# A change to a kernel

A Trainium2 kernel in raw Bass. Each change is traced through the code before it is run; then its result is given, and at the end why.

## The inputs

The reference program's inputs, by name, type and shape:

~~~text
L0_attn_a_x: float32 [8, 512, 128]
L0_attn_a_W_in: float32 [128, 256]
L0_attn_a_b_in: float32 [256]
L0_attn_a_W_gate: float32 [128, 256]
L0_attn_a_b_gate: float32 [256]
L0_attn_a_conv_w: float32 [256, 1, 4]
L0_attn_a_conv_b: float32 [256]
L0_attn_a_A_log: float32 [256, 16]
L0_attn_a_D_skip: float32 [256]
L0_attn_a_W_delta: float32 [256, 256]
L0_attn_a_b_delta: float32 [256]
L0_attn_a_W_B: float32 [256, 16]
L0_attn_a_W_C: float32 [256, 16]
L0_attn_a_W_out: float32 [256, 128]
L0_attn_a_b_out: float32 [128]
L0_attn_b_w_qkv: float32 [128, 384]
L0_attn_b_b_qkv: float32 [384]
L0_attn_b_w_out: float32 [128, 128]
L0_attn_b_b_out: float32 [128]
L0_ffn_wg: float32 [8, 128]
L0_ffn_bg: float32 [8]
L0_ffn_Wgate: float32 [8, 512, 128]
L0_ffn_Wup: float32 [8, 512, 128]
L0_ffn_Wdown: float32 [8, 128, 512]
~~~

## The kernel

This version passes the check below. Parts that the changes do not touch are left out, as marked.

~~~python
import concourse.bass as bass
from concourse import mybir
from contextlib import ExitStack
def hybrid_layer_kernel(nc, x, w_in, b_in, w_gate, b_gate, conv_w, conv_b, a_log, d_skip, w_delta,
                        b_delta, w_b, w_c, ssm_w_out, ssm_b_out, w_qkv, b_qkv, att_w_out, att_b_out,
                        router_w, router_b, ffn_gate, ffn_up, ffn_down, att_consts, moe_consts, out, stages=None):
    fp32 = mybir.dt.float32
    bf16 = mybir.dt.bfloat16
    ALU = mybir.AluOpType
    ACT = mybir.ActivationFunctionType
    AX = mybir.AxisListType
    if stages is None:
        stages = ("ssm", "moe", "att", "moe")
    B, L, D = x.shape
    P = 128
    T = B * L // P
    TB = L // P
# ... lines 18 to 22 left out
    E = router_w.shape[0]
# ... lines 24 to 26 left out
    TH = T // 2
    NB = (2 * P * TH + E * (P - 1)) // P
# ... lines 29 to 35 stand in the diff
    DECAYS = 4
    NH = 16
    DH = D // NH
    G = 4
    R = NH // G
    STRIDE, WINDOW = 32, 64
    KS_N = L // STRIDE
    BAND = P + 2 * WINDOW
# ... lines 44 to 46 left out
    TR = len(TERMS_Q) * DH
    ctx = ExitStack()
    with ctx:
        def sb(name, shape, dt=fp32):
            return ctx.enter_context(nc.sbuf_tensor(name, shape, dt))
        def sem(name):
            return ctx.enter_context(nc.semaphore(name))
        ts, ds = bass.ts, bass.ds
        bank = [ctx.enter_context(nc.psum_tensor(f"bank{i}", [P, 512], fp32)) for i in range(2)]
        score = [ctx.enter_context(nc.psum_tensor(f"score{i}", [P, 4, BAND], fp32)) for i in range(2)]
        bank += [score[i // 2][:, 2 * (i % 2):2 * (i % 2) + 2, :].rearrange("p a b -> p (a b)") for i in range(4)]
        bank += [ctx.enter_context(nc.psum_tensor(f"bank{i}", [P, 512], fp32)) for i in range(6, 8)]
        X = sb("X", [P, T, D])
        xnT = sb("xnT", [P, T * P])
        ident = sb("ident", [P, P])
        ones_row = sb("ones_row", [1, P])
        stats = sb("stats", [P, T, 6])
        mv = sb("mv", [P, T, 2])
        std = sb("std", [P, T])
        rstd = sb("rstd", [P, T])
        eps_col = sb("eps_col", [P, 1])
        zeros = sb("zeros", [P, D])
        xn = sb("xn", [P, 2, TB, D])
# ... lines 70 to 76 left out
        def tmp(name, shape, dt=fp32):
            return scr.enter_context(nc.sbuf_tensor(name, shape, dt))
# ... lines 79 to 115 left out
        decay = [[wd_sb[:, J * q + j, :, :].rearrange("p c d -> p (c d)") for j in range(J)] for q in range(DECAYS)]
        bank_y = [bank[4], bank[5]]
# ... lines 118 to 145 stand in the diff
        hid = tmp("hid", [P, 2, HID])
        hidT = tmp("hidT", [P, 2, HC, P])
        y_sb = tmp("y_sb", [P, 2, D])
# ... lines 149 to 156 stand in the diff
            at += n
        before, ones_sq, keep, thresholds, counting, fall, ones_e = mc_parts
# ... lines 159 to 161 left out
        wqkv_sb = tmp("wqkv_sb", [P, 3 * D])
        wo_sb = tmp("wo_sb", [P, G, D])
        bo_row = tmp("bo_row", [1, D])
# ... lines 165 to 171 stand in the diff
        qk_p = tmp("qk_p", [P, 2, 3, L], bf16)
        qs = tmp("qs", [P, 2, NH // 2, L], bf16)
        ks = tmp("ks", [P, 2, NH // 2, L], bf16)
        va = tmp("va", [P, 2, TB, NH, 32])
        vs_ = tmp("vs_", [P, 2, G, 32])
# ... lines 177 to 184 stand in the diff
        ots = tmp("ots", [P, 2, L])
        otn = tmp("otn", [P, G, L])
        rden = tmp("rden", [P, L])
        scr.close()
# ... lines 189 to 195 stand in the diff
        s_x = [sem(f"s_x{c}") for c in range(4)]
        s_cst = sem("s_cst")
        s_lnst = sem("s_lnst")
        s_var = sem("s_var")
        s_std = sem("s_std")
        s_rstd = sem("s_rstd")
        s_xn = sem("s_xn")
        s_xt = sem("s_xt")
        s_xnT = sem("s_xnT")
# ... lines 205 to 230 left out
        s_lg = sem("s_lg")
        s_rt = sem("s_rt")
# ... lines 233 to 243 stand in the diff
        s_xgT = sem("s_xgT")
        s_g = sem("s_g")
# ... lines 246 to 257 left out
        a_w = sem("a_w")
        a_cst = sem("a_cst")
# ... lines 260 to 263 left out
        a_sa = sem("a_sa")
        a_sp = sem("a_sp")
# ... lines 266 to 276 left out
        a_ma = sem("a_ma")
        a_mp = sem("a_mp")
# ... lines 279 to 284 left out
        a_ot = sem("a_ot")
        a_dn = sem("a_dn")
# ... lines 287 to 289 left out
        a_res = sem("a_res")
        block = ctx.enter_context(nc.Block())
        @block.sync
        def _(sp):
# ... lines 294 to 327 left out
            def moe_blocks(m, c):
# ... lines 329 to 344 left out
                for j in range(NB - 3, NB):
                    store(j, j % 2)
            def moe(k):
                m = stages[:k].count("moe")
                if k and stages[k - 1] == "ssm":
# ... lines 350 to 357 stand in the diff
            def attention(k):
                if k:
# ... lines 360 to 370 stand in the diff
                for dst, src in loads:
                    sp.dma_start(dst, src).then_inc(a_w, 16)
                sp.wait_ge(a_cst, 1)
                for r in range(R):
                    sp.dma_start(wo_sb[32 * r:32 * r + DH, :, :],
                                 att_w_out.rearrange("(g r d) n -> r d g n", g=G, r=R)[r]).then_inc(a_wo, 16)
# ... lines 377 to 418 left out
        def _(pool):
# ... lines 420 to 476 left out
            def moe(m):
                for c in range(2):
                    q = 2 * m + c
                    pool.wait_ge(s_row, q + 1)
                    pool.wait_ge(s_z, 32)
                    for t in range(TH):
# ... lines 483 to 489 stand in the diff
                        pool.wait_ge(s_ys[p], 16 * OF_PARITY[p] * (q + 1))
                    for t in range(TH):
                        for k in range(2):
                            nc.gpsimd.indirect_dma_start(
                                yg[c][:, k, t, :], None, sorted_y[c],
                                bass.IndirectOffsetOnAxis(ap=row[:, c, k, t:t + 1], axis=0)).then_inc(s_yg[t // TB], 16)
            if "moe" in stages and stages[0] != "att":
                moe(0)
            if "att" in stages:
                def att_split(b, p):
                    pool.wait_ge(a_sa, 2 * b + 1)
                    nc.gpsimd.tensor_tensor(qk_r[:, :, :], qk_f[:, :, :], qk_p[:, :, 0, :], ALU.subtract).then_inc(a_sp, 1)
                    pool.wait_ge(a_sa, 2 * b + 2)
                    pool.wait_ge(a_sp, 2 * b + 1)
# ... lines 504 to 513 stand in the diff
                att_next(0, 0)
# ... lines 515 to 518 left out
                if stages[-1] == "moe":
# ... lines 520 to 541 stand in the diff
                if k in (0, 1):
                    nc.scalar.activation(xz[:, p, k, PAD:], ps[:, :], ACT.Identity,
                                         bias=b_in_sb[:, k:k + 1]).then_inc(s_unita, 1)
                elif k in (2, 3):
                    if k == 2 and not (isinstance(b, int) and b == 0):
                        act.wait_ge(s_silu, b)
                    nc.scalar.activation(lin[:, k - 2, :], ps[:, :], ACT.Identity,
                                         bias=b_gate_sb[:, k - 2:k - 1]).then_inc(s_unita, 1)
                elif k in (4, 5):
                    nc.scalar.activation(lin[:, J + k - 4, :], ps[:, :], ACT.Identity,
                                         bias=conv_b_sb[:, k - 4:k - 3]).then_inc(s_unita, 1)
# ... lines 553 to 640 left out
            def att_split(b, p):
# ... lines 642 to 646 left out
                nc.scalar.activation(qk_p[:, :, 1, :], qk_r[:, :, :], ACT.Copy).then_inc(a_sa, 1)
            def att_xt(b, p):
                if not (isinstance(b, int) and b < 2):
                    act.wait_ge(a_v, b - 1)
                act.wait_ge(s_xnT, B * stages.index("att") + b + 1)
                nc.scalar.activation(xt[:, p, :], xnT[:, ts(b, L)], ACT.Copy).then_inc(a_xt, 1)
            def att_split_max(b, p, k):
# ... lines 654 to 671 stand in the diff
                        if not (isinstance(b, int) and b == 0 and g < 2):
                            act.wait_ge(a_pv, NH * b + R * (g - 1))
                        nc.scalar.activation(pts[:, g % 2, :], bank[1][:, :], ACT.Exp).then_inc(a_ef, 1)
                    act.wait_ge(a_t, NH * b + h_ + 1)
                    if not (isinstance(b, int) and b == 0 and h_ < 2):
                        act.wait_ge(a_pv, NH * b + h_ - 1)
                    nc.scalar.activation(pt[:, h_ % 2, WINDOW:TB * BAND - WINDOW],
                                         score[h_ % 2][:, :, :].rearrange("p a b -> p (a b)")[:, WINDOW:TB * BAND - WINDOW],
                                         ACT.Exp).then_inc(a_e, 1)
                    if h_ >= R + 1 and (h_ - R - 1) % R == 0:
# ... lines 682 to 688 stand in the diff
                    act.wait_ge(s_aneg, 1)
# ... lines 690 to 698 left out
                elif stage == "moe":
                    for c in range(2):
                        moe_blocks(stages[:k].count("moe"), c)
                else:
# ... lines 703 to 710 stand in the diff
                        if more:
                            att_split(b + 2, p)
                    att_step(0, 0, 0)
                    with act.Fori(0, (B - 4) // 2) as i:
# ... lines 715 to 757 stand in the diff
                    if not (isinstance(b, int) and b == 0):
                        pe.wait_ge(s_unita, 9 * b - 1)
                elif k == 1:
                    if not (isinstance(b, int) and b == 0):
                        pe.wait_ge(s_unita, 9 * b)
                elif k == 7:
# ... lines 764 to 901 left out
            def att_project(b, p):
# ... lines 903 to 907 left out
                for c in range(2):
                    mm = nc.tensor.matmul(bank[6 + c][:, :], wqkv_sb[:, ts(c, D)], xt[:, p, :], start=True, stop=True)
                mm.then_inc(a_qk, 1)
                if not (isinstance(b, int) and b == 0):
                    pe.wait_ge(a_mx, NH * b)
                for t in range(TB):
                    nc.tensor.matmul(bank[2][:, ts(t, P)], xt[:, p, ts(t, P)], wqkv_sb[:, 2 * D:], start=True, stop=True,
                                     skip_group_check=True)
                wv = wqkv_sb[:, 2 * D:].rearrange("p (g r d) -> p r g d", g=G, r=R)
                for r in range(R):
# ... lines 918 to 924 stand in the diff
                else:
                    pe.wait_ge(a_ef, G * b)
                    pe.wait_ge(a_rd, G * b - 1)
                for z in range(2):
                    for qt in range(TB):
                        for m in range(NH // 2):
                            mm = nc.tensor.matmul(bank[z][:, ds(P * qt + KS_N * m, KS_N)],
                                                  qs[64 * z:64 * z + TR, p, m, ts(qt, P)],
                                                  ks[64 * z:64 * z + TR, p, m, 0:L:STRIDE], start=True, stop=True,
# ... lines 934 to 939 stand in the diff
                        if u_ >= 2:
                            pe.wait_ge(a_mx, NH * b + u_ - 1)
                        elif not (isinstance(b, int) and b == 0):
                            pe.wait_ge(a_e, NH * b)
                        sc = score[u_ % 2]
                        for c in range(2):
                            nc.tensor.matmul(sc[:, 2 * c:2 * c + 2, :], identb[:, :],
                                             band_q[:, None, :].to_broadcast([P, 2, BAND]), start=True, stop=False,
                                             skip_group_check=True)
                        for r in range(R):
                            z, m = r // 2, 2 * g + r % 2
                            k0 = P * qt - WINDOW
                            mm = nc.tensor.matmul(sc[:, r, lo:hi], qs[64 * z:64 * z + TR, p, m, ts(qt, P)],
                                                  ks[64 * z:64 * z + TR, p, m, k0 + lo:k0 + hi], start=False, stop=True,
                                                  skip_group_check=True)
                        mm.then_inc(a_s, 1)
            def att_max(b, p):
                pe.wait_ge(a_mn, b + 1)
# ... lines 958 to 964 stand in the diff
                        pe.wait_ge(a_va, b + 1 if last else b + 2)
                    else:
                        pe.wait_ge(a_ef, G * b + g)
                    nc.tensor.matmul(bank[1][:, :], identb[:, :], far_k, start=True, stop=False, skip_group_check=True)
                    for r in range(R):
                        h_ = R * g + r
                        at = 64 * (h_ % 2)
                        mm = nc.tensor.matmul(bank[1][32 * r:32 * r + KS_N, :], ks[at:at + TM, p, h_ // 2, 0:L:STRIDE],
                                              qs[at:at + TM, p, h_ // 2, :], start=False, stop=True, skip_group_check=True)
                    mm.then_inc(a_tf, 1)
                def near(h_):
# ... lines 976 to 980 left out
                    for c in range(2):
                        nc.tensor.matmul(sc[:, 2 * c:2 * c + 2, :], identb[:, :],
                                         band_k[:, None, :].to_broadcast([P, 2, BAND]), start=True, stop=False,
                                         skip_group_check=True)
                    at = 64 * (h_ % 2)
                    for kt in range(TB):
                        lo, hi = reach[kt]
                        q0 = P * kt - WINDOW
                        mm = nc.tensor.matmul(sc[:, kt, lo:hi], ks[at:at + TM, p, h_ // 2, ts(kt, P)],
                                              qs[at:at + TM, p, h_ // 2, q0 + lo:q0 + hi], start=False, stop=True,
                                              skip_group_check=True)
                    mm.then_inc(a_t, 1)
                def sums(h_):
# ... lines 994 to 999 stand in the diff
                    pe.wait_ge(a_e, NH * b + h_ + 1)
                    for kt in range(TB):
                        lo, hi = reach[kt]
                        q0 = P * kt - WINDOW
                        nc.tensor.matmul(acc[ts(r, 32), q0 + lo:q0 + hi], va[:, p, kt, h_, :],
                                         pt[:, h_ % 2, BAND * kt + lo:BAND * kt + hi], start=(kt == 0), stop=False,
                                         skip_group_check=True)
                    nc.tensor.matmul(acc[ts(r, 32), :], vs_[ts(r, 32), p, g, :], pts[ts(r, 32), g % 2, :],
                                     start=False, stop=True, skip_group_check=True).then_inc(a_pv, 1)
                pe.wait_ge(a_ml[p], 96 * (k + 1))
                for h_ in range(NH):
                    if h_ % R == 0:
                        far(h_ // R)
# ... lines 1013 to 1018 stand in the diff
            def att_spread(b, g, last):
                pe.wait_ge(a_ot, G * b + g + 1)
                if g == 0 and isinstance(b, int) and b == 0:
                    pe.wait_ge(a_ma, 1)
                elif g == 0:
                    pe.wait_ge(a_res, b)
                elif g == G - 1 and not last:
# ... lines 1026 to 1032 stand in the diff
                    nc.tensor.matmul(bank[0][:, ts(t, P)], ones_row[:, :], bo_row[:, :], start=True, stop=False,
                                     skip_group_check=True)
                    for g in range(G):
# ... lines 1036 to 1051 stand in the diff
                    pe.wait_ge(s_diag, J * KC)
                    pe.wait_ge(s_cst, 6)
# ... lines 1054 to 1063 left out
                else:
                    pe.wait_ge(a_wo, 16 * R)
                    pe.wait_ge(s_cst, 7)
                    pe.wait_ge(s_xnT, B * (k + 1))
                    att_scores(0, 0, 0)
                    att_max(0, 0)
                    att_project(1, 1)
                    att_step(0, 0, 0)
                    with pe.Fori(0, (B - 4) // 2) as i:
# ... lines 1073 to 1114 stand in the diff
                if not (isinstance(b, int) and b < 2):
                    dve.wait_ge(s_da, 2 * NS * (b - 1))
                vec.scalar_tensor_tensor(out=dt[:, p, :, :], in0=pre_dt[:, :, :], scalar=0.0, in1=soft[:, :, :],
                                         op0=ALU.max, op1=ALU.add).then_inc(s_dt, 1)
# ... lines 1119 to 1167 left out
            def moe_route(m, c):
                q = 2 * m + c
                n = [ROUTE_STEPS * q]
                def then(ins):
                    n[0] += 1
                    ins.then_inc(s_rt, 1)
                    dve.wait_ge(s_rt, n[0])
                big = lambda a: a[:, :, None].to_broadcast([P, TH, E])
# ... lines 1176 to 1224 stand in the diff
                for r in range(DIGITS - 2, -1, -1):
                    then(vec.scalar_tensor_tensor(out=word[:, :], in0=word[:, :], scalar=float(E), in1=digit(r),
                                                  op0=ALU.mult, op1=ALU.add))
                vec.tensor_copy(expert[:, c, :], word[:, :]).then_inc(s_row, 1)
# ... lines 1229 to 1315 left out
            def att_normalise(b, g):
                dve.wait_ge(a_dn, G * b + g + 1)
                if not (isinstance(b, int) and b == 0 and g == 0):
                    dve.wait_ge(a_on, G * b + g)
                vec.reciprocal(rden[:, :], bank[0][:, :]).then_inc(a_rd, 1)
                dve.wait_ge(a_rd, G * b + g + 1)
                vec.tensor_tensor(otn[:, g, :], ots[:, g % 2, :], rden[:, :], ALU.mult).then_inc(a_on, 1)
            def att_residual(b):
# ... lines 1324 to 1332 stand in the diff
                    att_inputs(b + 2, p)
                att_residual(b)
            def att_begin():
                if stages[0] != "att":
                    for p in range(2):
                        dve.wait_ge(s_ys[p], 16 * OF_PARITY[p] * 2)
                vec.memset(wo_sb[:, :, :], 0.0).then_inc(a_cst, 1)
                vec.memset(va[:, :, :, :, :], 0.0).then_inc(a_cst, 1)
                vec.memset(vs_[:, :, :, :], 0.0).then_inc(a_cst, 1)
                vec.memset(ks[:, :, :, :], 1.0).then_inc(a_cst, 1)
                dve.wait_ge(a_cst, 4)
# ... lines 1344 to 1351 stand in the diff
                layer_norm(k, 0)
                if stages[k] == "att":
                    att_begin()
            begin(0)
            for k, stage in enumerate(stages):
                layer_norm(k, 1)
# ... lines 1358 to 1373 left out
                elif stage == "moe":
# ... lines 1375 to 1378 left out
                    moe_finish(stages[:k].count("moe"))
                else:
                    att_maxima(0)
                    att_inputs(1, 1)
                    att_step(0, 0)
                    with dve.Fori(0, (B - 4) // 2) as i:
# ... lines 1385 to 1396 stand in the diff
        "L0_attn_b_w_qkv", "L0_attn_b_b_qkv", "L0_attn_b_w_out", "L0_attn_b_b_out", "L0_ffn_wg", "L0_ffn_bg",
        "L0_ffn_Wgate", "L0_ffn_Wup", "L0_ffn_Wdown"]
def kernel(**inputs):
# ... lines 1400 to 1422 left out
    args.append(nc.dram_tensor("att_consts", consts.shape, _mybir.dt.float32, kind="ExternalInput").ap())
# ... lines 1424 to 1428 left out
    args.append(nc.dram_tensor("moe_consts", routing.shape, _mybir.dt.float32, kind="ExternalInput").ap())
# ... lines 1430 to 1434 left out
~~~

## The check

Each version is built for the chip and then run in the instruction-level simulator with its race detector on. The run must end, and the outputs must be finite and agree with the reference within bounds. A version can fail by a data race, a semaphore race, a deadlock, NaN or inf, wrong values, a read of memory that it has not written, or a refusal by the build. The simulator fills memory that was never written with NaN and refuses most reads of bytes that still belong to an earlier tile. The race detector takes semaphore waits and drains, with what follows from them, as order. Queue order serves between TensorE's matmuls and transposes, except in the row-tile case below; on another engine it does not order a compute instruction's write after an earlier compute instruction's read, whatever the distance. It also counts as data races, when nothing orders them, two engines on one PSUM bank and 32-partition quadrant, reads included; two matmuls from different row tiles of one tiling mode into one bank and quadrant; and two Pool instructions in which different Q7 cores both read or both write the same 16 partitions, the cores being counted from each operand's start partition. A wait on an engine's compute instruction covers its earlier compute instructions. Most reads of SBUF or PSUM bytes last written under another tensor's name are refused, padding included.

## Change 1, to the kernel above

~~~diff
--- before.py
+++ after.py
@@ -29,7 +29,8 @@
     ROUTE_STEPS = 34
     DIGITS = 5
     WORDS = (NB - 3) // (DIGITS - 1) + 1
-    BESIDE = 7600
+    BESIDE = 12008
+    ABOVE = 512
     OF_PARITY = ((NB + 1) // 2, NB // 2)
     ROWS_B = 4
     LEAD = 4
@@ -118,28 +119,7 @@
         bank_pre = [bank[6], bank[7]]
         scr.close()
         scr = ExitStack()
-        xna = tmp("xna", [P, T, D])
-        logits = tmp("logits", [P, TH, E])
-        lrank = tmp("lrank", [P, TH, E])
-        rest = tmp("rest", [P, TH, E])
-        one1 = tmp("one1", [P, TH, E])
-        one2 = tmp("one2", [P, TH, E])
-        both = tmp("both", [P, TH, E])
-        top = tmp("top", [P, 6, TH])
-        tot = tmp("tot", [P, E, TH])
-        upto = tmp("upto", [P, E, TH])
-        over = tmp("over", [P, E, TH])
-        n_blocks = tmp("n_blocks", [P, E])
-        ends = tmp("ends", [P, E])
-        starts = tmp("starts", [P, E])
-        place = tmp("place", [P, E, TH])
-        placed = tmp("placed", [P, 2, TH, E])
-        row_f = tmp("row_f", [P, 2, TH])
-        ended = tmp("ended", [1, NB, E])
-        expert_f = tmp("expert_f", [1, 2 + NB])
-        word = tmp("word", [1, WORDS])
-        expert = tmp("expert", [1, 2, WORDS], mybir.dt.int32)
-        mc = tmp("mc", [P, 2 * P + E * TH + TH + NB + E + E])
+        xna_late = tmp("xna_late", [P, TH, D])
         xg = tmp("xg", [P, 2, D])
         xgT = tmp("xgT", [P, 2, P])
         sg = tmp("sg", [P, 2, HID])
@@ -149,8 +129,30 @@
         yg = [tmp("yg0", [P, 2, TH, D])]
         beside = tmp("beside", [P, BESIDE])
         yg.append(tmp("yg1", [P, 2, TH, D]))
+        above = tmp("above", [P, ABOVE])
         pick_w = tmp("pick_w", [P, 2, 2, TH])
         row = tmp("row", [P, 2, 2, TH], mybir.dt.uint32)
+        xna = [tmp("xna_early", [P, TH, D]), xna_late]
+        ones3 = tmp("ones3", [P, 3, TH, E])
+        one1, one2, lrank = (ones3[:, i, :, :] for i in range(3))
+        over = lrank.rearrange("p t e -> p (t e)").rearrange("p (e t) -> p e t", e=E)
+        ended = ones3[0:1, :, :, :].rearrange("p a t e -> p (a t e)")[:, 0:NB * E].rearrange("p (n e) -> p n e", e=E)
+        placed = tmp("placed", [P, 2, TH, E])
+        logits, both = placed[:, 0, :, :], placed[:, 1, :, :]
+        rest = tmp("rest", [P, TH, E])
+        place = rest[:, :, :].rearrange("p t e -> p (t e)").rearrange("p (e t) -> p e t", e=E)
+        top = tmp("top", [P, 6, TH])
+        counts = tmp("counts", [P, 2, TH * E])
+        tot = tmp("tot", [P, E, TH])
+        upto = tmp("upto", [P, E, TH])
+        n_blocks = tmp("n_blocks", [P, E])
+        ends = tmp("ends", [P, E])
+        starts = tmp("starts", [P, E])
+        row_f = tmp("row_f", [P, 2, TH])
+        expert_f = tmp("expert_f", [1, 2 + NB])
+        word = tmp("word", [1, WORDS])
+        expert = tmp("expert", [1, 2, WORDS], mybir.dt.int32)
+        mc = tmp("mc", [P, 2 * P + E * TH + TH + NB + E + E])
         mc_parts, at = [], 0
         for n in (P, P, E * TH, TH, NB, E, E):
             mc_parts.append(mc[:, at:at + n])
@@ -165,7 +167,7 @@
         bqk_sb = tmp("bqk_sb", [P, 2])
         bv_all = tmp("bv_all", [P, NH, DH])
         bv_str = tmp("bv_str", [P, G, DH])
-        consts_f = tmp("consts_f", [P, 2 * BAND + L + P])
+        den_pick = tmp("den_pick", [P, P])
         consts_b = tmp("consts_b", [P, 2 * BAND + L], bf16)
         qk_f = tmp("qk_f", [P, 2, L])
         qk_r = tmp("qk_r", [P, 2, L])
@@ -177,8 +179,7 @@
         mxw = tmp("mxw", [P, TB, 2, NH // 2])
         mxs = tmp("mxs", [P, TB, 2, NH // 2])
         mxn = tmp("mxn", [P, TB, 2, NH // 2])
-        m_f = tmp("m_f", [NH, L])
-        m_r = tmp("m_r", [NH, L])
+        m_f, m_r = qk_r[0:NH, 0, :], qk_r[0:NH, 1, :]
         m_p = tmp("m_p", [NH, 3, L], bf16)
         pt = tmp("pt", [P, 2, TB * BAND])
         pts = tmp("pts", [P, 2, L])
@@ -189,7 +190,7 @@
         band_q = consts_b[:, 0:BAND]
         band_k = consts_b[:, BAND:2 * BAND]
         far_k = consts_b[:, 2 * BAND:]
-        den_pick = consts_f[:, 2 * BAND + L:]
+        consts_f = pt[:, :, :].rearrange("p a b -> p (a b)")[:, 0:2 * BAND + L]
         sorted_x = [nc.dram_tensor(f"sorted_x{c}", (NB * P, D), fp32).ap() for c in range(2)]
         sorted_y = [nc.dram_tensor(f"sorted_y{c}", (NB * P, D), fp32).ap() for c in range(2)]
         qk_dram = nc.dram_tensor("qk_parts", (2, 2, 3, P, L), bf16).ap()
@@ -233,11 +234,11 @@
         s_df = sem("s_df")
         s_re = sem("s_re")
         s_both = sem("s_both")
+        s_cnt = sem("s_cnt")
         s_pr = sem("s_pr")
         s_row = sem("s_row")
         s_mc = sem("s_mc")
         s_z = sem("s_z")
-        s_xna = sem("s_xna")
         s_sc = [sem(f"s_sc{c}") for c in range(2)]
         s_xl = [sem(f"s_xl{p}") for p in range(2)]
         s_tx = sem("s_tx")
@@ -350,8 +351,9 @@
                     sp.wait_ge(s_res, B)
                 elif k:
                     sp.wait_ge(a_res, B)
-                sp.dma_start(mc[:, :], moe_consts).then_inc(s_mc, 16)
                 if m == 0:
+                    if not (k and stages[k - 1] == "att"):
+                        sp.dma_start(mc[:, :], moe_consts).then_inc(s_mc, 16)
                     sp.dma_start(wd_sb[:, :, :, :], ffn_down).then_inc(s_wd, 16)
                 for c in range(2):
                     moe_blocks(m, c)
@@ -360,11 +362,13 @@
                     for p in range(2):
                         sp.wait_ge(s_ys[p], 16 * OF_PARITY[p] * 2)
                 sp.wait_ge(s_cst, 7)
+                if "moe" not in stages[:k]:
+                    sp.dma_start(mc[:, :], moe_consts).then_inc(s_mc, 16)
                 bv = b_qkv[2 * D:]
                 loads = [(wqkv_sb[:, :], w_qkv), (bo_row[:, :], att_b_out.rearrange("(a n) -> a n", a=1)),
                          (bqk_sb[:, :], b_qkv[0:2 * D].rearrange("(c p) -> p c", p=P)),
                          (bv_all[:, :, :], bv.rearrange("(a h d) -> a h d", a=1, h=NH).to_broadcast([P, NH, DH])),
-                         (consts_f[:, :], att_consts)]
+                         (consts_f, att_consts[:, 0:2 * BAND + L]), (den_pick[:, :], att_consts[:, 2 * BAND + L:])]
                 for r in range(R):
                     loads.append((bv_str[ts(r, 32), :, :],
                                   bv.rearrange("(g r d) -> r g d", g=G, r=R)[r:r + 1].to_broadcast([32, G, DH])))
@@ -483,7 +487,7 @@
                         for k in range(2):
                             nc.gpsimd.indirect_dma_start(
                                 sorted_x[c], bass.IndirectOffsetOnAxis(ap=row[:, c, k, t:t + 1], axis=0),
-                                xna[:, TH * c + t, :], None).then_inc(s_sc[c], 16)
+                                xna[c][:, t, :], None).then_inc(s_sc[c], 16)
                 for c in range(2):
                     q = 2 * m + c
                     for p in range(2):
@@ -504,10 +508,10 @@
                     nc.gpsimd.tensor_tensor(qk_p[:, :, 2, :], qk_r[:, :, :], qk_p[:, :, 1, :], ALU.subtract).then_inc(a_sp, 1)
                 def att_split_max(b, p):
                     pool.wait_ge(a_ma, 3 * b + 2)
-                    nc.gpsimd.tensor_tensor(m_r[:, :], m_f[:, :], m_p[:, 0, :], ALU.subtract).then_inc(a_mp, 1)
+                    nc.gpsimd.tensor_tensor(m_r, m_f, m_p[:, 0, :], ALU.subtract).then_inc(a_mp, 1)
                     pool.wait_ge(a_ma, 3 * b + 3)
                     pool.wait_ge(a_mp, 2 * b + 1)
-                    nc.gpsimd.tensor_tensor(m_p[:, 2, :], m_r[:, :], m_p[:, 1, :], ALU.subtract).then_inc(a_mp, 1)
+                    nc.gpsimd.tensor_tensor(m_p[:, 2, :], m_r, m_p[:, 1, :], ALU.subtract).then_inc(a_mp, 1)
                 def att_next(b, p):
                     att_split(b, p)
                     att_split_max(b, p)
@@ -520,22 +524,30 @@
                     moe(stages.count("moe") - 1)
         @block.scalar
         def _(act):
-            def layer_norm(k):
-                for c in range(2):
-                    act.wait_ge(s_var, 2 * k + c + 1)
-                    if k == 0 and c == 0:
-                        act.wait_ge(s_cst, 2 if stages[0] == "ssm" else 7)
-                    nc.scalar.activation(std[:, ts(c, TH)], mv[:, ts(c, TH), 1], ACT.Sqrt, bias=eps_col[:, :]).then_inc(s_std, 1)
-                    for b in range(c * B // 2, (c + 1) * B // 2):
-                        act.wait_ge(s_xt, B * k + b + 1)
-                        nc.scalar.activation(xnT[:, ts(b, L)], bank[b % 2][:, :], ACT.Copy).then_inc(s_xnT, 1)
-                    if stages[k] == "moe":
-                        q = 2 * stages[:k].count("moe") + c
-                        act.wait_ge(s_df, q + 1)
-                        nc.scalar.activation(top[:, 3, :], top[:, 2, :], ACT.Exp).then_inc(s_re, 1)
-                    elif stages[k] == "att" and c == 0:
+            def deviations(k, c):
+                act.wait_ge(s_var, 2 * k + c + 1)
+                if k == 0 and c == 0:
+                    act.wait_ge(s_cst, 2 if stages[0] == "ssm" else 7)
+                nc.scalar.activation(std[:, ts(c, TH)], mv[:, ts(c, TH), 1], ACT.Sqrt, bias=eps_col[:, :]).then_inc(s_std, 1)
+            def transposed(k, c, first_bank):
+                for b in range(c * B // 2, (c + 1) * B // 2):
+                    act.wait_ge(s_xt, B * k + b + 1)
+                    nc.scalar.activation(xnT[:, ts(b, L)], bank[first_bank + b % 2][:, :], ACT.Copy).then_inc(s_xnT, 1)
+            def moe_exp(m, c):
+                act.wait_ge(s_df, 2 * m + c + 1)
+                nc.scalar.activation(top[:, 3, :], top[:, 2, :], ACT.Exp).then_inc(s_re, 1)
+            def layer_norm(k, c):
+                deviations(k, c)
+                transposed(k, c, 0)
+                if stages[k] == "moe":
+                    moe_exp(stages[:k].count("moe"), c)
+            def layer_norms(k):
+                if not (k and stages[k - 1] == "att"):
+                    layer_norm(k, 0)
+                    if stages[k] == "att":
                         att_xt(0, 0)
                         att_split(0, 0)
+                layer_norm(k, 1)
             def ssm_read(b, p, k):
                 act.wait_ge(s_unit, 9 * b + k + 1)
                 ps = bank_pre[(k + (k > 5)) % 2]
@@ -654,18 +666,20 @@
                 act.wait_ge(a_mt, b + 1)
                 if not (isinstance(b, int) and b == 0):
                     act.wait_ge(a_ml[1 - p], 96 * (k + p))
-                nc.scalar.activation(m_f[:, :], bank[0][0:NH, :], ACT.Copy).then_inc(a_ma, 1)
+                nc.scalar.activation(m_f, bank[0][0:NH, :], ACT.Copy).then_inc(a_ma, 1)
                 act.wait_ge(a_ma, 3 * b + 1)
-                nc.scalar.activation(m_p[:, 0, :], m_f[:, :], ACT.Copy).then_inc(a_ma, 1)
+                nc.scalar.activation(m_p[:, 0, :], m_f, ACT.Copy).then_inc(a_ma, 1)
                 act.wait_ge(a_mp, 2 * b + 1)
-                nc.scalar.activation(m_p[:, 1, :], m_r[:, :], ACT.Copy).then_inc(a_ma, 1)
-            def att_exps(b, p):
+                nc.scalar.activation(m_p[:, 1, :], m_r, ACT.Copy).then_inc(a_ma, 1)
+            def att_exps(b, p, at_head=None):
                 def sums(g):
                     act.wait_ge(a_pv, NH * b + R * (g + 1))
                     if not (isinstance(b, int) and b == 0 and g < 2):
                         act.wait_ge(a_on, G * b + g - 1)
                     nc.scalar.activation(ots[:, g % 2, :], bank[6 + g % 2][:, :], ACT.Copy).then_inc(a_ot, 1)
                 for h_ in range(NH):
+                    if at_head and h_ in at_head:
+                        at_head[h_]()
                     g = h_ // R
                     if h_ % R == 0:
                         act.wait_ge(a_tf, G * b + g + 1)
@@ -682,7 +696,7 @@
                         sums((h_ - R - 1) // R)
                 sums(G - 1)
             for k, stage in enumerate(stages):
-                layer_norm(k)
+                layer_norms(k)
                 if stage == "ssm":
                     act.wait_ge(s_w, 16 * 18)
                     nc.scalar.activation(a_exp[:, :, :], a_log_sb[:, :, :], ACT.Exp).then_inc(s_aneg, 1)
@@ -703,8 +717,10 @@
                     att_xt(1, 1)
                     att_split_max(0, 0, 0)
                     att_split(1, 1)
-                    def att_step(b, p, i, more=True):
-                        att_exps(b, p)
+                    def att_step(b, p, i, more=True, at_head=None):
+                        att_exps(b, p, at_head)
+                        if at_head:
+                            transposed(k + 1, 0, 6)
                         if more:
                             att_xt(b + 2, p)
                         att_split_max(b + 1, 1 - p, i)
@@ -715,43 +731,52 @@
                         att_step(2 * i + 1, 1, i + 1)
                         att_step(2 * i + 2, 0, i + 1)
                     att_step(B - 3, 1, B // 2 - 1)
-                    att_step(B - 2, 0, B // 2 - 1, False)
-                    att_exps(B - 1, 1)
+                    follow = k + 1 < len(stages)
+                    att_step(B - 2, 0, B // 2 - 1, False, {10: lambda: deviations(k + 1, 0)} if follow else None)
+                    att_exps(B - 1, 1, {3: lambda: moe_exp(stages[:k].count("moe"), 0)} if follow else None)
         @block.tensor
         def _(pe):
-            def layer_norm(k):
-                if k == 0:
+            def transposes(k, c, first_bank):
+                moe = stages[k] == "moe"
+                if k == 0 and c == 0:
                     pe.wait_ge(s_cst, 3)
-                moe = stages[k] == "moe"
-                for b in range(B):
+                for b in range(c * B // 2, (c + 1) * B // 2):
                     p = b % 2
                     pe.wait_ge(s_xn, B * k + b + 1)
                     if B * k + b >= 2:
                         pe.wait_ge(s_xnT, B * k + b - 1)
                     for t in range(TB):
-                        src = xna[:, TB * b + t, :] if moe else xn[:, p, t, :]
-                        mm = nc.tensor.transpose(bank[p][:, ts(t, P)], src, ident[:, :])
+                        src = xna[c][:, (TB * b + t) % TH, :] if moe else xn[:, p, t, :]
+                        mm = nc.tensor.transpose(bank[first_bank + p][:, ts(t, P)], src, ident[:, :])
                     mm.then_inc(s_xt, 1)
-                    if moe and b % (B // 2) == B // 2 - 1:
-                        moe_route(k, 2 * b // B)
-                    elif stages[k] == "att" and b == B // 2 - 1:
-                        pe.wait_ge(a_w, 16 * 9)
+            def layer_norms(k):
+                moe = stages[k] == "moe"
+                for c in range(2):
+                    if c == 0 and k and stages[k - 1] == "att":
+                        continue
+                    transposes(k, c, 0)
+                    if moe:
+                        moe_logits(k, c)
+                        moe_counts(k, c)
+                    elif stages[k] == "att" and c == 0:
+                        pe.wait_ge(a_w, 16 * 10)
                         pe.wait_ge(a_cst, 10)
                         att_project(0, 0)
-            def moe_route(k, c):
+            def moe_logits(k, c):
                 m = stages[:k].count("moe")
                 pe.wait_ge(s_xnT, B * k + (c + 1) * B // 2)
                 pe.wait_ge(s_wf, 16 * 4)
                 if c:
-                    pe.wait_ge(s_row, 2 * m + c)
+                    pe.wait_ge(s_cnt, 2 * m + c)
                 for t in range(TH):
                     mm = nc.tensor.matmul(bank[7][:, ts(t, E)], xnT[:, ts(TH * c + t, P)], rw_sb[:, :], start=True,
                                           stop=True, skip_group_check=True)
                 mm.then_inc(s_lg, 1)
-                pe.wait_ge(s_both, 2 * m + c + 1)
-                flat = both[:, :, :].rearrange("p t e -> p (t e)")
-                nc.tensor.matmul(bank[6][:, 0:TH * E], ones_sq, flat, start=True, stop=True, skip_group_check=True)
-                nc.tensor.matmul(bank[6][:, TH * E:2 * TH * E], before, flat, start=True, stop=True,
+            def moe_counts(k, c):
+                pe.wait_ge(s_both, 2 * stages[:k].count("moe") + c + 1)
+                flat = both.rearrange("p t e -> p (t e)")
+                nc.tensor.matmul(bank[7][:, TH * E:2 * TH * E], ones_sq, flat, start=True, stop=True, skip_group_check=True)
+                nc.tensor.matmul(bank[7][:, 2 * TH * E:3 * TH * E], before, flat, start=True, stop=True,
                                  skip_group_check=True).then_inc(s_pr, 1)
             def ssm_unit(b, p, k, part=None):
                 if k == 0:
@@ -918,7 +943,7 @@
                     mm = nc.tensor.matmul(bank[4][32 * r:32 * r + KS_N, 0:G * DH], xt[:, p, 0:L:STRIDE], wv[:, r, :, :],
                                           start=True, stop=True)
                 mm.then_inc(a_v, 1)
-            def att_scores(b, p, k):
+            def att_scores(b, p, k, between=None):
                 pe.wait_ge(a_ld[p], 384 * (k + 1))
                 if isinstance(b, int) and b == 0:
                     pe.wait_ge(a_va, 1)
@@ -934,6 +959,8 @@
                                                   skip_group_check=True)
                     mm.then_inc(a_ss, 1)
                 for qt in range(TB):
+                    if between and qt == 1:
+                        between()
                     lo, hi = reach[qt]
                     for g in range(G):
                         u_ = G * qt + g
@@ -958,7 +985,7 @@
                 for qt in range(TB):
                     mm = nc.tensor.transpose(bank[0][0:NH, ts(qt, P)], mxn[:, qt, :, :].rearrange("p z m -> p (z m)"), ident[:, :])
                 mm.then_inc(a_mt, 1)
-            def att_heads(b, p, k, last):
+            def att_heads(b, p, k, last, counts=None):
                 TM = TR + 3
                 def far(g):
                     if g == 0:
@@ -994,6 +1021,8 @@
                     g, r = h_ // R, h_ % R
                     acc = bank[6 + g % 2]
                     if r == 0:
+                        if counts and g == 1:
+                            pe.wait_ge(s_cnt, 2 * stages[:counts].count("moe") + 1)
                         pe.wait_ge(a_ef, G * b + g + 1)
                         if not (isinstance(b, int) and b == 0 and g < 2):
                             pe.wait_ge(a_ot, G * b + g - 1)
@@ -1013,6 +1042,8 @@
                     near(h_)
                     if h_:
                         sums(h_ - 1)
+                    if counts and h_ == 3:
+                        moe_counts(counts, 0)
                     if h_ >= R + 2 and (h_ - R - 2) % R == 0:
                         att_spread(b, (h_ - R - 2) // R, last)
                 sums(NH - 1)
@@ -1026,7 +1057,7 @@
                     pe.wait_ge(a_ma, 3 * (b + 1) + 1)
                 else:
                     pe.wait_ge(a_rd, G * b + g)
-                nc.tensor.matmul(bank[0][:, :], den_pick, ots[:, g % 2, :], start=True, stop=True).then_inc(a_dn, 1)
+                nc.tensor.matmul(bank[0][:, :], den_pick[:, :], ots[:, g % 2, :], start=True, stop=True).then_inc(a_dn, 1)
             def att_out(b):
                 pe.wait_ge(a_on, G * (b + 1))
                 for t in range(TB):
@@ -1036,16 +1067,16 @@
                         mm = nc.tensor.matmul(bank[0][:, ts(t, P)], otn[:, g, ts(t, P)], wo_sb[:, g, :], start=False,
                                               stop=(g == G - 1), skip_group_check=True)
                 mm.then_inc(a_op, 1)
-            def att_step(b, p, k, project=True):
+            def att_step(b, p, k, project=True, between=None):
                 att_heads(b, p, k, False)
-                att_scores(b + 1, 1 - p, k + p)
+                att_scores(b + 1, 1 - p, k + p, between)
                 att_max(b + 1, 1 - p)
                 att_spread(b, G - 1, False)
                 if project:
                     att_project(b + 2, p)
                 att_out(b)
             for k, stage in enumerate(stages):
-                layer_norm(k)
+                layer_norms(k)
                 if stage == "ssm":
                     pe.wait_ge(s_xnT, B * (k + 1))
                     pe.wait_ge(s_w, 16 * 18)
@@ -1073,42 +1104,53 @@
                         att_step(2 * i + 1, 1, i)
                         att_step(2 * i + 2, 0, i + 1)
                     att_step(B - 3, 1, B // 2 - 2)
-                    att_step(B - 2, 0, B // 2 - 1, False)
-                    att_heads(B - 1, 1, B // 2 - 1, True)
+                    follow = k + 1 < len(stages)
+                    def next_first_half():
+                        pe.wait_ge(a_ot, G * (B - 1))
+                        transposes(k + 1, 0, 6)
+                        moe_logits(k + 1, 0)
+                    att_step(B - 2, 0, B // 2 - 1, False, next_first_half if follow else None)
+                    att_heads(B - 1, 1, B // 2 - 1, True, k + 1 if follow else None)
                     att_spread(B - 1, G - 1, True)
                     att_out(B - 1)
         @block.vector
         def _(dve):
             vec = nc.vector
-            def layer_norm(k, c):
-                moe = stages[k] == "moe"
+            def statistics(k, c):
                 if k and stages[k - 1] == "ssm":
                     dve.wait_ge(s_res, B)
                 elif k and stages[k - 1] == "moe":
                     dve.wait_ge(s_ad, T * stages[:k].count("moe") - (TH if c == 0 else 0))
                 elif k:
-                    dve.wait_ge(a_res, B)
+                    dve.wait_ge(a_res, B // 2 * (c + 1))
                 for t in range(TH * c, TH * (c + 1)):
                     if k == 0 and t % (T // 4) == 0:
                         dve.wait_ge(s_x[4 * t // T], 16)
                     vec.bn_stats(stats[:, t, :], X[:, t, :]).then_inc(s_lnst, 1)
+            def variances(k, c):
                 dve.wait_ge(s_lnst, T * k + TH * (c + 1))
                 for t in range(TH * c, TH * (c + 1)):
                     vs = vec.bn_aggr(mv[:, t, :], stats[:, t, :])
                 vs.then_inc(s_var, 1)
+            def normalise(k, c):
+                moe = stages[k] == "moe"
                 dve.wait_ge(s_std, 2 * k + c + 1)
                 vec.reciprocal(rstd[:, ts(c, TH)], std[:, ts(c, TH)]).then_inc(s_rstd, 1)
                 dve.wait_ge(s_rstd, 2 * k + c + 1)
                 for b in range(c * B // 2, (c + 1) * B // 2):
-                    if B * k + b >= 2:
+                    if B * k + b >= 2 and not moe:
                         dve.wait_ge(s_xt, B * k + b - 1)
                     for t in range(TB):
                         g = b * TB + t
-                        dst = xna[:, g, :] if moe else xn[:, b % 2, t, :]
+                        dst = xna[c][:, g % TH, :] if moe else xn[:, b % 2, t, :]
                         vs = vec.tensor_scalar(dst, X[:, g, :], mv[:, g, 0:1], rstd[:, g:g + 1],
                                                ALU.subtract, ALU.mult)
                     vs.then_inc(s_xn, 1)
-                if moe:
+            def layer_norm(k, c):
+                statistics(k, c)
+                variances(k, c)
+                normalise(k, c)
+                if stages[k] == "moe":
                     moe_route(stages[:k].count("moe"), c)
             def ssm_dt(b, p):
                 dve.wait_ge(s_soft, 3 * b + 3)
@@ -1176,49 +1218,51 @@
                 fallb = fall[:, None, :].to_broadcast([P, TH, E])
                 tile_first = lambda a: a.rearrange("p e t -> p t e")
                 expert_first = lambda a: a.rearrange("p (t e) -> p e t", e=E)
-                dve.wait_ge(s_mc, 16 * (m + 1))
+                dve.wait_ge(s_mc, 16)
                 dve.wait_ge(s_lg, q + 1)
-                then(vec.tensor_tensor(logits[:, :, :], bank[7][:, 0:TH * E].rearrange("p (t e) -> p t e", e=E),
+                then(vec.tensor_tensor(logits, bank[7][:, 0:TH * E].rearrange("p (t e) -> p t e", e=E),
                                        rb_sb[:, None, :].to_broadcast([P, TH, E]), ALU.add))
-                then(vec.tensor_reduce(top[:, 0, :], logits[:, :, :], AX.X, ALU.max))
-                then(vec.tensor_tensor(one1[:, :, :], logits[:, :, :], big(top[:, 0, :]), ALU.is_equal))
-                then(vec.tensor_tensor(lrank[:, :, :], one1[:, :, :], fallb, ALU.mult))
-                then(vec.tensor_reduce(top[:, 4, :], lrank[:, :, :], AX.X, ALU.max))
-                then(vec.tensor_tensor(one1[:, :, :], fallb, big(top[:, 4, :]), ALU.is_equal))
-                then(vec.scalar_tensor_tensor(out=rest[:, :, :], in0=one1[:, :, :], scalar=-3.0e38, in1=logits[:, :, :],
+                then(vec.tensor_reduce(top[:, 0, :], logits, AX.X, ALU.max))
+                then(vec.tensor_tensor(one1, logits, big(top[:, 0, :]), ALU.is_equal))
+                then(vec.tensor_tensor(lrank, one1, fallb, ALU.mult))
+                then(vec.tensor_reduce(top[:, 4, :], lrank, AX.X, ALU.max))
+                then(vec.tensor_tensor(one1, fallb, big(top[:, 4, :]), ALU.is_equal))
+                then(vec.scalar_tensor_tensor(out=rest[:, :, :], in0=one1, scalar=-3.0e38, in1=logits,
                                               op0=ALU.mult, op1=ALU.add))
                 then(vec.tensor_reduce(top[:, 1, :], rest[:, :, :], AX.X, ALU.max))
                 vec.tensor_tensor(top[:, 2, :], top[:, 1, :], top[:, 0, :], ALU.subtract).then_inc(s_df, 1)
-                then(vec.tensor_tensor(one2[:, :, :], rest[:, :, :], big(top[:, 1, :]), ALU.is_equal))
-                then(vec.tensor_tensor(lrank[:, :, :], one2[:, :, :], fallb, ALU.mult))
-                then(vec.tensor_reduce(top[:, 5, :], lrank[:, :, :], AX.X, ALU.max))
-                then(vec.tensor_tensor(one2[:, :, :], fallb, big(top[:, 5, :]), ALU.is_equal))
-                vec.tensor_tensor(both[:, :, :], one1[:, :, :], one2[:, :, :], ALU.add).then_inc(s_both, 1)
+                then(vec.tensor_tensor(one2, rest[:, :, :], big(top[:, 1, :]), ALU.is_equal))
+                then(vec.tensor_tensor(lrank, one2, fallb, ALU.mult))
+                then(vec.tensor_reduce(top[:, 5, :], lrank, AX.X, ALU.max))
+                then(vec.tensor_tensor(one2, fallb, big(top[:, 5, :]), ALU.is_equal))
+                vec.tensor_tensor(both, one1, one2, ALU.add).then_inc(s_both, 1)
                 dve.wait_ge(s_re, q + 1)
                 then(vec.tensor_scalar(top[:, 4, :], top[:, 3, :], 1.0, None, ALU.add))
                 then(vec.reciprocal(pick_w[:, c, 0, :], top[:, 4, :]))
                 vec.tensor_tensor(pick_w[:, c, 1, :], top[:, 3, :], pick_w[:, c, 0, :], ALU.mult)
                 dve.wait_ge(s_pr, q + 1)
-                then(vec.tensor_copy(tot[:, :, :], expert_first(bank[6][:, 0:TH * E])))
+                vec.tensor_copy(counts[:, :, :], bank[7][:, TH * E:3 * TH * E].rearrange("p (a n) -> p a n", a=2)).then_inc(s_cnt, 1)
+                dve.wait_ge(s_cnt, q + 1)
+                then(vec.tensor_copy(tot[:, :, :], expert_first(counts[:, 0, :])))
                 then(vec.tensor_tensor_scan(upto[:, :, :].rearrange("p e t -> p (e t)"), keep,
                                             tot[:, :, :].rearrange("p e t -> p (e t)"), 0.0, ALU.mult, ALU.add))
-                then(vec.tensor_tensor(over[:, :, :], upto[:, :, TH - 1:TH].to_broadcast([P, E, TH]),
+                then(vec.tensor_tensor(over, upto[:, :, TH - 1:TH].to_broadcast([P, E, TH]),
                                        thresholds[:, None, :].to_broadcast([P, E, TH]), ALU.is_gt))
-                then(vec.tensor_reduce(n_blocks[:, :], over[:, :, :], AX.X, ALU.add))
+                then(vec.tensor_reduce(n_blocks[:, :], over, AX.X, ALU.add))
                 then(vec.tensor_tensor_scan(ends[:, :], ones_e, n_blocks[:, :], 0.0, ALU.mult, ALU.add))
                 then(vec.tensor_tensor(starts[:, :], ends[:, :], n_blocks[:, :], ALU.subtract))
                 then(vec.tensor_tensor(upto[:, :, :], upto[:, :, :], tot[:, :, :], ALU.subtract))
-                then(vec.scalar_tensor_tensor(out=place[:, :, :], in0=starts[:, :, None].to_broadcast([P, E, TH]),
+                then(vec.scalar_tensor_tensor(out=place, in0=starts[:, :, None].to_broadcast([P, E, TH]),
                                               scalar=float(P), in1=upto[:, :, :], op0=ALU.mult, op1=ALU.add))
-                then(vec.tensor_tensor(place[:, :, :], place[:, :, :], expert_first(bank[6][:, TH * E:2 * TH * E]), ALU.add))
+                then(vec.tensor_tensor(place, place, expert_first(counts[:, 1, :]), ALU.add))
                 for k, one in enumerate((one1, one2)):
-                    then(vec.tensor_tensor(placed[:, k, :, :], one[:, :, :], tile_first(place[:, :, :]), ALU.mult))
+                    then(vec.tensor_tensor(placed[:, k, :, :], one, tile_first(place), ALU.mult))
                 then(vec.tensor_reduce(row_f[:, :, :], placed[:, :, :, :], AX.X, ALU.add))
                 vec.tensor_copy(row[:, c, :, :], row_f[:, :, :])
-                then(vec.tensor_tensor(ended[:, :, :], ends[0:1, None, :].to_broadcast([1, NB, E]),
+                then(vec.tensor_tensor(ended, ends[0:1, None, :].to_broadcast([1, NB, E]),
                                        counting[0:1, :, None].to_broadcast([1, NB, E]), ALU.is_le))
                 vec.memset(expert_f[:, 0:2], 0.0)
-                then(vec.tensor_reduce(expert_f[:, 2:], ended[:, :, :], AX.X, ALU.add))
+                then(vec.tensor_reduce(expert_f[:, 2:], ended, AX.X, ALU.add))
                 then(vec.tensor_scalar(expert_f[:, :], expert_f[:, :], float(E - 1), None, ALU.min))
                 digit = lambda r: expert_f[:, r:r + (WORDS - 1) * (DIGITS - 1) + 1:DIGITS - 1]
                 then(vec.tensor_copy(word[:, :], digit(DIGITS - 1)))
@@ -1324,9 +1368,11 @@
                 dve.wait_ge(a_op, b + 1)
                 xs = X[:, ts(b, TB), :]
                 vec.tensor_tensor(xs, xs, bank[0][:, :].rearrange("p (t d) -> p t d", t=TB), ALU.add).then_inc(a_res, 1)
-            def att_step(b, p, inputs=True):
+            def att_step(b, p, inputs=True, follow=None):
                 for g in range(G - 1):
                     att_normalise(b, g)
+                    if follow:
+                        (statistics, variances, normalise)[g](follow, 0)
                 att_maxima(b + 1)
                 att_normalise(b, G - 1)
                 if inputs:
@@ -1344,8 +1390,8 @@
                 vec.memset(va[:, :, :, :, DH:DH + 1], 1.0).then_inc(a_cst, 1)
                 for r in range(R):
                     vec.memset(vs_[32 * r:32 * r + KS_N, :, :, DH:DH + 1], 1.0).then_inc(a_cst, 1)
-                dve.wait_ge(a_w, 16 * 9)
-                vec.tensor_copy(consts_b[:, :], consts_f[:, 0:2 * BAND + L]).then_inc(a_cst, 1)
+                dve.wait_ge(a_w, 16 * 10)
+                vec.tensor_copy(consts_b[:, :], consts_f).then_inc(a_cst, 1)
                 dve.wait_ge(a_cst, 10)
                 att_inputs(0, 0)
             def begin(k):
@@ -1385,12 +1431,13 @@
                         att_step(2 * i + 1, 1)
                         att_step(2 * i + 2, 0)
                     att_step(B - 3, 1)
-                    att_step(B - 2, 0, False)
+                    follow = k + 1 if k + 1 < len(stages) else None
+                    att_step(B - 2, 0, False, follow)
+                    if follow:
+                        moe_route(stages[:k].count("moe"), 0)
                     for g in range(G):
                         att_normalise(B - 1, g)
                     att_residual(B - 1)
-                    if k + 1 < len(stages):
-                        begin(k + 1)
 _INS = ["L0_attn_a_x", "L0_attn_a_W_in", "L0_attn_a_b_in", "L0_attn_a_W_gate", "L0_attn_a_b_gate",
         "L0_attn_a_conv_w", "L0_attn_a_conv_b", "L0_attn_a_A_log", "L0_attn_a_D_skip", "L0_attn_a_W_delta",
         "L0_attn_a_b_delta", "L0_attn_a_W_B", "L0_attn_a_W_C", "L0_attn_a_W_out", "L0_attn_a_b_out",
~~~

### Trace

1. Hunks in order.
- Constants: BESIDE 7600 → 12008, new ABOVE 512.
- MoE scratch reordered. `xna` splits into early and late halves. `one1`/`one2`/`lrank` share `ones3`, `logits`/`both` share `placed`, `place` shares `rest`, and `over` and `ended` alias `ones3`. `counts` is new.
- Attention scratch: `den_pick` is its own tile, `consts_f` is a view of `pt`, and `m_f`, `m_r` are views of `qk_r[0:NH]`.
- Semaphores: `s_cnt` added, `s_xna` dropped.
- SP: `mc` loaded once, ten `a_w` loads.
- Pool: scatters from `xna[c]`; the split of the maxima uses the new views.
- ACT: layer norm cut into pieces, with callbacks at heads 10 and 3.
- PE: transposes to banks 6/7 between score tiles; counts move to bank 7.
- DVE: statistics, variances and normalise inside `att_step(B-2)`, then an early `moe_route`.

2. Load count: three plain loads, `bv_all`, `consts_f` and `den_pick` make 6, plus R = 4 gives 10. The printed PE and DVE waits both say `16 * 10`. This agrees.

3. Does `consts_f` inside `pt` get overwritten too early? DVE copies it to `consts_b` before `a_cst` reaches 10. ACT writes `pt` only after `a_t`, from PE, which has waited `a_cst, 10`. It closes there, and `pt` is both the written and the read name.

4. Does early routing memory lie clear of attention? With D=128, L=512 and the scratch sizes printed, pt/pts/ots/otn/rden are 8192+4096+4096+8192+2048 bytes. BESIDE is 48032 bytes and ABOVE 2048. The base sum depends on omitted tiles, so it cannot be formed fully. The printed sizes do not contradict a placement of `pick_w` and all later MoE tiles above attention.

5. Routing aliases. `over` is written after `lrank` was last reduced under `then`. `place` follows the `rest` compare under `then`. `placed[:, 1]` overwrites `both` after `s_pr`, which follows the PE reads. `ended` follows both `placed` products. NB*E against 3*TH*E: with B=8 and E=8, 39*8=312 against 384. `then` calls: the tot copy still counts once and the `counts` copy uses `s_cnt`, so 34 stands.

6. Bank 7 during the early route. PE waits `a_ot, G*(B-1)`, so ACT has read banks 6 and 7 for batch B-2. Logits follow the `s_xnT` wait, so ACT has left bank 7. `moe_counts` at head 3 waits `s_both`, after DVE's logits read. `sums(4)` waits `s_cnt`, after the `counts` copy. Heads 0 to 3 use bank 6. No conflict.

7. Deadlock at head 10? ACT waits `s_var`, which DVE gives after `att_normalise(B-2, 1)`. That needs PE's spread 1 at its head 10, which needs ACT's sums(1), issued at head 9, and exp 9. All precede the callback. Normalise waits `s_std`, given there. PE's transposes wait `s_xn` and `s_xnT`; ACT reaches `transposed` after finishing exps of B-2, whose PE sums are issued before `att_scores`. At head 3 of B-1, `moe_exp` needs `s_df`; DVE reached the route after `att_residual(B-2)`, whose `att_out` precedes these heads. No cycle.

8. `statistics` waits `a_res, B//2`, and only tiles of the first half are read; the second half waits `a_res, B`. `xna[0]` is outside `xn`, so the dropped `s_xt` wait for MoE is not needed for the `xn` slots.

9. `m_f`, `m_r` in `qk_r`: who uses these bytes around batch b? Pool's `att_split(b)` writes `qk_r`, ACT reads it for `qk_p[:, :, 1, :]`, and Pool reads it for `qk_p[:, :, 2, :]` with `a_sp` to 2b+2. Can ACT's `m_f` write collide with that last read? ACT waits `a_mt, b+1`. That follows the scores, which wait `a_ld`, the loads of the stored parts; the third part must be finished for them. This direction closes through the data flow.

10. The other direction: does the next `att_split` overwrite `m_r` while it is read? Pool's queue for b=0 then b=1:
- `tensor_tensor(m_r, m_f, m_p[:, 0, :])`, `a_mp` = 1.
- wait `a_ma, 3`, wait `a_mp, 1`.
- `tensor_tensor(m_p[:, 2, :], m_r, m_p[:, 1, :])`, `a_mp` = 2, reading `qk_r[0:16, 1, :]`.
- wait `a_sa, 3`.
- `tensor_tensor(qk_r[:, :, :], ...)`, writing the same 16 partitions and columns.

Nothing printed on Pool waits for `a_mp` = 2 before the last write.

11. Does `a_sa` = 3 carry that order? ACT's prologue runs `att_split_max(0, 0, 0)` then `att_split(1, 1)`. The former's last wait is `a_mp, 2 * b + 1`, value 1, which covers the `m_r` write and not its second read. The first operation of `att_split(1, 1)` depends on batch 1's projection. PE issues `att_project(1, 1)` before `att_heads(0)`, and only the heads wait `a_ml`, the semaphore downstream of `a_mp` = 2. So that path skips the read. Earlier, `m_r` was rewritten only in the next `att_split_max`, behind ACT's `a_ml[1 - p]` wait; the new alias advances the overwrite ahead of it.

12. Middle trip, b=3: Pool's second read raises `a_mp` to 8; then split(4) waits `a_sa, 9`. ACT ran split_max(3) with `a_mp, 7`, then split(4). PE's project(4) follows scores(3) and max(3), and spread waits at most `a_ma, 3*3+1`. Again 8 is not waited. For the last, b=B-1, no split follows. ACT's lines 642 to 646 are left out and could hold a further wait; the printed code gave them no reason to wait on the maxima's third part.

13. Does Pool's own order serve? The Trainium skill's GPSIMD page warns that consecutive Pool instructions are not a barrier between the Q7 cores and that completion gates only what waits on a semaphore. Here the same core owns partitions 0-15, so silicon may be benign, but outside TensorE the check's detector does not take queue order for a compute instruction's write after an earlier compute instruction's read.

14. Forecast: waits for banks, the early route and the load counts appear sound. The overlap of `m_r` with the next batch's `qk_r` write has no printed order and recurs for each batch, so a data race should be reported first. The omitted ACT lines leave some doubt.

Verdict before the run: it fails with a data race (chance of passing: 30 in 100).

### Result

The version failed with a data race.

~~~text
RaceCondition: Single-core race (core 0)
WRITE(qk_r) without proper synchronization with prior op READ(qk_r) which is Pool instruction #308, but this WRITE is only synchronized with Pool instructions through #307.
Prior Instruction I-1344 :  PL TensorTensor wait:S[a_mp]>=1 out=[dt.bfloat16@m_p_set+1024:[[1536, 16], [1, 512]]] in=[dt.float32@qk_r_set+512:[[1024, 16], [1, 512]], dt.bfloat16@m_p_set+512:[[1536, 16], [1, 512]]] op=AluOpType.subtract  update:S[a_mp]++1
Current Instruction I-1346 :  PL TensorTensor wait:S[a_sa]>=3 out=[dt.float32@qk_r_set:[[1024, 128], [1, 1024]]] in=[dt.float32@qk_f_set:[[1024, 128], [1, 1024]], dt.bfloat16@qk_p_set:[[3072, 128], [1536, 2], [1, 512]]] op=AluOpType.subtract  update:S[a_sp]++1
~~~

## Trying a fix

Steps 10 to 13 found this fault. I-1344 is the Pool subtraction that reads `m_r`, `qk_r` columns from 512 on partitions 0 to 15. I-1346 is batch 1's whole `qk_r` write behind `a_sa` 3, synchronized only through #307, not #308. Pool must wait for `a_mp` 2 first.

~~~diff
--- before.py
+++ after.py
@@ -513,4 +513,5 @@
                     pool.wait_ge(a_mp, 2 * b + 1)
                     nc.gpsimd.tensor_tensor(m_p[:, 2, :], m_r, m_p[:, 1, :], ALU.subtract).then_inc(a_mp, 1)
+                    pool.wait_ge(a_mp, 2 * b + 2)
                 def att_next(b, p):
                     att_split(b, p)
~~~

Each batch raises `a_mp` twice, so `2 * b + 2` is reached by the second subtraction itself and orders its read before the next batch's `qk_r` write. ACT's reads of `m_f` and `m_r` already end before `a_ma` 3b+3, which Pool waits. No cycle arises, because Pool waits only for its own issued instruction. The remaining risk is a hidden fault in the early route or in the placement of its tiles, whose base sum rests on left-out lines. Chance of passing: 80 in 100.

The patched version passed the check.

The run confirms that the added wait closes the race and that no second fault shows under the check; the patched version was not run on a chip. The patch cures the missing order and keeps the whole change. It gives up only the overlap of Pool's second maxima subtraction with the next batch's first split. For the last batch the wait orders no such write, since no split follows.

## Why change 1 failed

The deciding rule is the check's: outside TensorE, queue order does not order a compute instruction's write after an earlier compute instruction's read. Before the change `m_r` was its own tile, which no `att_split` wrote.

Both operands start at partition 0, so core 0 does both accesses on partitions 0 to 15. The Trainium skill's GPSIMD page says that a core starts the next instruction once its own share is finished, so by that page only the checker objects.

The trace in hindsight. Steps 10 and 11 decided it: they name the very read, the write and the semaphore values. Step 12's numbers for b=3 recount correctly: 8, 9, 7 and 10.

Step 14 is false in "recurs for each batch": for b=B-1 no split follows, as step 12 itself found.

Step 5 used B=8 and E=8, which the printed input shapes give. Step 4 left a base sum open, and steps 11 and 12 rested on ACT lines left out. The message settles that those lines supply no order for the second read, and its shapes confirm L=512. The patched version adds only an `a_mp` wait to the failing one, so the layout, the early routing and the bank 7 changes hold under the check.

To carry over. When a scratch tile becomes a view of a buffer that the next batch's earlier stage rewrites, find every reader of the view and check that a semaphore wait or a drain, or what follows from one, orders that reader and not only the instruction before it ahead of the rewrite. This holds under the check even where both stand on one Pool queue.
